# A change to a kernel

A Trainium2 kernel in raw Bass. Each change is traced through the code before it is run; then its result is given, and at the end why.

## The inputs

From the reference program:

~~~python
kernel_name = 'mk_gnn_preln_d4_gnn_r32_43f6e4'
~~~

The reference program's inputs, by name, type and shape:

~~~text
x: float32 [1250, 128]
src: int32 [21250]
dst: int32 [21250]
edge_attr_16: float32 [21250, 16]
edge_weight1: float32 [21250, 1]
L0_gnn_batch_num: int32 [8]
L0_gnn_W1: float32 [128, 128]
L0_gnn_W2: float32 [128, 128]
L0_gnn_Wo: float32 [128, 128]
L0_gnn_Wn: float32 [128, 128]
L0_gnn_gamma: float32 [128]
L0_gnn_beta: float32 [128]
L1_gnn_W_w: float32 [128, 128]
L1_gnn_W_b: float32 [128]
L1_gnn_a_w: float32 [4, 64]
L1_gnn_a_b: float32 [4]
L2_gnn_weights: float32 [5, 128, 256]
L2_gnn_atts: float32 [5, 2, 256]
L2_gnn_biases: float32 [5, 128]
L2_gnn_edge_ws: float32 [5, 256, 16]
L2_gnn_edge_bs: float32 [5, 256]
L3_gnn_W_in: float32 [128, 128]
L3_gnn_b_in: float32 [128]
L3_gnn_W1: float32 [128, 256]
L3_gnn_b1: float32 [256]
L3_gnn_W2: float32 [256, 128]
L3_gnn_b2: float32 [128]
L3_gnn_clearance: float32 [1]
~~~

## The kernel

This version passes the check below. Parts that the changes do not touch are left out, as marked.

~~~python
from contextlib import ExitStack
import concourse.bass as bass
from concourse import mybir
F32 = mybir.dt.float32
BF16 = mybir.dt.bfloat16
F16 = mybir.dt.float16
I32 = mybir.dt.int32
ALU = mybir.AluOpType
ACT = mybir.ActivationFunctionType
AX_X = mybir.AxisListType.X
P = 128
BIG = 1.0e30
# ... lines 13 to 16 left out
HALF = 64
RING = 6
PAIR = 3
GROUP = 4
LANES = 8
HOTS = 8
STEP = 145
PER_BANK = 3
# ... lines 25 to 27 left out
    def step(self, ins):
        self.n += 1
        ins.then_inc(self.done, 1)
        self.eng.wait_ge(self.done, self.start + self.n)
# ... lines 32 to 34 left out
    def take(self, shape, dt=F32):
# ... lines 36 to 61 left out
def graph_kernel(nc, a, out):
    N, D = a["x"].shape
    E = a["src"].shape[0]
    T = -(-N // P)
    LAST = N - (T - 1) * P
    NP = T * P
# ... lines 68 to 70 left out
    UE = -(-(UF + 1) // 10) * 10
    UC = UE + UN
    assert 0 < ODD < P and UC % 10 == 0
    USED = (EA + T * (P - 1)) // P
# ... lines 75 to 77 left out
    NCH = G * GC
    assert CH <= NCH and CH % 2 == 0
    H1, F1 = a["L1_gnn_a_w"].shape[0], a["L1_gnn_a_w"].shape[1] // 2
# ... lines 81 to 84 left out
    AT = H2 * NA + 1
    HEAD = 2048
    SLOTS = 84
    REGION = 3 * 512
    KEYS = T * T
# ... lines 90 to 97 left out
    with ctx:
        def sb(name, shape, dt=F32):
            return ctx.enter_context(nc.sbuf_tensor(name, shape, dt))
        ps = ctx.enter_context(nc.psum_tensor("ps", [P, 4096], F32))
        lane = sb("lane", [P, P])
        lane16 = sb("lane16", [P, P], BF16)
        part = sb("part", [P, 1])
# ... lines 105 to 123 left out
        hT = sb("hT", [P, NP])
# ... lines 125 to 127 left out
        NB = NP // HALF
# ... lines 129 to 131 left out
        arena = sb("arena", [P, max(W0 + 2 * T * HF2, (3 * T + 2 * H1 + 8) * NP)], BF16)
        onehotT = arena[:, 0:H0]
        blockmask = arena[:, H0:H0 + NCH * 2 * NB].rearrange("p (c s b) -> p c s b", s=2, b=NB)
        wide = arena[:, W0:W0 + 2 * T * HF2].bitcast(F32).rearrange("p (t f) -> p t f", t=T)
# ... lines 136 to 139 left out
        scratch = sb("scratch", [P, 5300])
# ... lines 141 to 147 left out
        w1x = sb("w1x", [P, D + 2 * H1])
# ... lines 149 to 151 left out
        bias1 = sb("bias1", [P, D + 2 * H1])
        ab1 = sb("ab1", [P, H1])
# ... lines 154 to 156 left out
        g.nc, g.a, g.out, g.N, g.D, g.T = nc, a, out, N, D, T
        g.LAST, g.NP, g.E, g.EA, g.UE = LAST, NP, E, EA, UE
        g.UN, g.UC, g.CH, g.G, g.GC, g.NCH = UN, UC, CH, G, GC, NCH
        g.H1, g.F1, g.H2, g.F2, g.L, g.HF2 = H1, F1, H2, F2, L, HF2
        g.HID, g.STEPS, g.DT, g.AT, g.HEAD, g.table = HID, STEPS, DT, AT, HEAD, table
        g.sorted_d, g.ps, g.lane, g.lane16, g.part = sorted_d, ps, lane, lane16, part
# ... lines 163 to 168 left out
        g.hT, g.wide, g.small, g.stat, g.rec, g.arena, g.onehotT = hT, wide, small, stat, rec, arena, onehotT
        g.blockmask, g.idx, g.scratch = blockmask, idx, scratch
        g.carry_in, g.carry_on, g.reset, g.unreal, g.logits, g.attr_part = carry_in, carry_on, reset, unreal, logits, attr_part
        g.w0, g.w1x, g.w2x, g.ew, g.attr_vec, g.bias1, g.ab1 = w0, w1x, w2x, ew, attr_vec, bias1, ab1
# ... lines 173 to 190 left out
def constants(g):
    nc = g.nc
    made, split, xin, beyond = g.sem("const_made"), g.sem("const_dve"), g.sem("x_loaded"), g.sem("beyond_rows")
    T, LAST, NP = g.T, g.LAST, g.NP
    with nc.Block(name="constants") as block:
        @block.gpsimd
        def _(pool):
            pool.iota(g.lane[:], [[1, P]], base=1, channel_multiplier=0, allow_small_or_imprecise_dtypes=True)
            pool.iota(g.lane16[:], [[1, P]], base=1, channel_multiplier=0, allow_small_or_imprecise_dtypes=True)
            pool.iota(g.part[:], [[0, 1]], base=1, channel_multiplier=1, allow_small_or_imprecise_dtypes=True)
            pool.iota(g.tens[:], [[1, T]], base=0, channel_multiplier=0, allow_small_or_imprecise_dtypes=True)
            pool.iota(g.nodeid[:], [[1, NP]], base=0, channel_multiplier=0, allow_small_or_imprecise_dtypes=True)
            pool.iota(g.chunkid[:], [[1, g.NC2]], base=0, channel_multiplier=0,
                      allow_small_or_imprecise_dtypes=True).then_inc(made, 1)
        @block.vector
        def _(dve):
            dve.memset(g.x[:, T - 1, :], 0.0).then_inc(split, 1)
# ... lines 208 to 211 left out
            dve.wait_ge(made, 1)
            for out, op in ((g.ident, ALU.is_equal), (g.ident16, ALU.is_equal), (g.identb, ALU.is_equal),
                            (g.upper, ALU.is_gt), (g.upper16, ALU.is_gt), (g.lower, ALU.is_lt)):
                dve.tensor_scalar(out[:], g.lane[:], g.part[:, 0:1], None, op)
            for n, rows in enumerate((g.NC2, g.NCH)):
                dve.tensor_scalar(g.small[:, 0, n:n + 1], g.part[:], float(P * rows - 1), None, ALU.add).then_inc(beyond, 1)
            dve.wait_ge(beyond, 2)
            for n in range(2):
                dve.scalar_tensor_tensor(g.spill[:, n:n + 1], g.part[:], float(g.ODD), g.small[:, 0, n:n + 1], ALU.is_gt, ALU.mult)
        @block.sync
        def _(sp):
            sp.dma_start(g.x[:, 0:T - 1, :], g.a["x"][0:(T - 1) * P, :].rearrange("(t p) d -> p t d", p=P)).then_inc(xin, 16)
            sp.wait_ge(split, 1)
            sp.dma_start(g.x[0:LAST, T - 1, :], g.a["x"][(T - 1) * P:, :]).then_inc(xin, 16)
            sp.wait_ge(xin, 32)
def prologue(g):
    with g.nc.Block(name="prologue") as block:
        load_edges(g, block)
        pair_places(g, block)
        loaded = load_weights(g, block)
        edge_places(g, block)
        move_edges(g, block)
        fold_weights(g, block, loaded)
        copied = node_norm(g, "n0", block)
# ... lines 236 to 242 stand in the diff
def load_edges(g, block):
    a, UE, UN, UC = g.a, g.UE, g.UN, g.UC
    g.s_ends, g.s_w, g.s_attr, g.s_self = g.sem("ends_loaded"), g.sem("w_loaded"), g.sem("attr_loaded"), g.sem("self_loops")
    g.s_zero, g.s_zero2 = g.sem("edges_zeroed"), g.sem("pairs_zeroed")
    lot = Lot(g.arena[:, 25600:51200])
# ... lines 248 to 251 left out
    flat = g.attr_part[:].rearrange("p c q -> p (c q)")
    g.rec2 = flat[:, 0:g.NC2 * PAIR].rearrange("p (c k) -> p c k", k=PAIR)
    g.pair_in = flat[:, g.NC2 * PAIR:(g.NC2 + UE) * PAIR].rearrange("p (c k) -> p c k", k=PAIR)
    UF, whole = g.UF, P * g.UF
    @block.sync
    def _(sp):
# ... lines 258 to 260 left out
        for side, name in ((1, "dst"), (0, "src")):
            sp.dma_start(g.ends_i[0:g.ODD, side, UF:UF + 1], a[name][whole:].unsqueeze(1)).then_inc(g.s_ends, 16)
# ... lines 263 to 279 left out
def pair_places(g, block):
    nc, UE, T, NC2, KEYS = g.nc, g.UE, g.T, g.NC2, g.KEYS
# ... lines 282 to 294 left out
    parts = lot.take([P, 2, UE])
# ... lines 296 to 301 left out
    lines = lot.take([2, UE, KEYS], BF16)
# ... lines 303 to 307 left out
    which = lot.take([P, 3])
    pos = g.idx[:, 1, :]
    bank = [g.ps[:, 512 * k:512 * k + 512] for k in range(8)]
    count, n_chunks, first, end = bank[0][0:KEYS, 0:UE], small[0:KEYS, 0:1], small[0:KEYS, 1:2], small[0:KEYS, 2:3]
    @block.vector
    def _(dve):
        c = Chain(dve, q["dve"])
        dve.memset(g.rec2, 0.0).then_inc(g.s_zero2, 1)
        for n, (at, step) in enumerate(((0, 1), (T // 2 - 1, T // 2), (T - 1, T))):
# ... lines 317 to 323 left out
        for k in range(BATCHES):
            cols = slice(k * B, (k + 1) * B)
            dve.tensor_tensor(hot[0:P, cols, :], g.nodeid[0:P, 0:KEYS].unsqueeze(1).broadcast_to([P, B, KEYS]),
                              key[0:P, cols].unsqueeze(2).broadcast_to([P, B, KEYS]), ALU.is_equal).then_inc(q["hot"], 1)
# ... lines 328 to 348 left out
        dve.tensor_copy(parts[0:KEYS, 1, :], low_i[0:KEYS]).then_inc(q["split"], 1)
# ... lines 350 to 364 left out
        for k in range(BATCHES):
# ... lines 366 to 369 left out
            dve.tensor_reduce(picks[0:P, k * B:(k + 1) * B], prod[0:P, k % 2], AX_X, ALU.add).then_inc(q["picked"], 1)
# ... lines 371 to 383 left out
    def _(pe):
        for k in range(BATCHES):
            pe.wait_ge(q["hot"], k + 1)
            for col in range(k * B, (k + 1) * B):
                mm = pe.matmul(count[:, col:col + 1], hot[0:P, col, :], g.ones16[0:P, 0:1], start=True, stop=True)
        mm.then_inc(q["counted"], 1)
        pe.wait_ge(q["total"], 1)
        pe.matmul(bank[1][0:KEYS, 0:1], g.upper[0:KEYS, 0:KEYS], n_chunks, start=True, stop=True).then_inc(q["first"], 1)
        pe.wait_ge(q["split"], 1)
# ... lines 393 to 410 left out
    def _(sp):
        sp.wait_ge(q["apart"], 1)
        for w in range(2):
            for n in range(2):
                sp.dma_start(lines[w:w + 1, n * HALVES:(n + 1) * HALVES, :], apart[0:HALVES, w, n, :]).then_inc(q["rows_here"], 16)
# ... lines 416 to 427 left out
def edge_places(g, block):
    nc = g.nc
    UC, UE, T, NCH = g.UC, g.UE, g.T, g.NCH
# ... lines 431 to 440 left out
    def sb(name, shape, dt=F32):
# ... lines 442 to 447 left out
    before = sb("before", [P, UC, 2, T], BF16)
# ... lines 449 to 462 left out
    bank = [g.ps[:, 512 * k:512 * k + 512] for k in range(8)]
# ... lines 464 to 533 left out
    def _(pe):
        pe.sem_inc(s_cnt, 2)
        with pe.Fori(0, PAIRS) as i:
            for u in range(2):
# ... lines 538 to 542 left out
                for k in range(B):
                    mm = pe.matmul(bank[4 + u][:, k * T:(k + 1) * T], hot[0:P, u, k, :],
                                   dhi[0:P, bass.ds((2 * i + u) * B + k, 1), :].rearrange("p o t -> p (o t)"), start=True, stop=True)
                mm.then_inc(s_cnt, 1)
# ... lines 547 to 552 left out
        with pe.Fori(0, PAIRS) as i:
            for u in range(2):
                pe.wait_ge(s_dst16, 2 * i + u + 1)
                pe.wait_ge(s_rank, 2 * i + u + 1)
                for k in range(B):
# ... lines 558 to 561 left out
                    mm = pe.matmul(bank[2 + 3 * u + k // 4][0:P, (k % 4) * P:(k % 4 + 1) * P],
                                   dst16[0:P, u, k:k + 1].broadcast_to([P, P]), g.ident16[0:P, 0:P],
                                   start=True, stop=True)
                mm.then_inc(s_look, 1)
# ... lines 566 to 593 left out
def pair_sums(g, block, W):
    nc, T, NP, NC2 = g.nc, g.T, g.NP, g.NC2
    HALF_ROW = T // 2 * P
    REGION, USED = g.REGION, 2 * HALF_ROW
# ... lines 598 to 600 left out
    g.evicted, g.region_free, g.spilled = g.sem("pairs_evicted"), g.sem("pairs_region_free"), g.sem("counts_spilled")
    C = g.C = g.arena[:, 0:2 * T * NP].bitcast(F32).rearrange("p (t n) -> p t n", t=T)
# ... lines 603 to 612 left out
    def _(dve):
        dve.wait_ge(q["loaded"], 16)
        for k in range(NC2 // GROUP):
# ... lines 616 to 618 left out
            wide = [P, GROUP, P]
# ... lines 620 to 651 left out
    def _(act):
        act.sem_inc(g.region_free, 2)
        for r in range(2 * T):
# ... lines 655 to 659 left out
            found = g.ps[:, at:at + USED].rearrange("p (s k n) -> p s k n", k=2, n=P)
            for k, into in enumerate((W, C)):
                act.copy(into[:, t, half * HALF_ROW:(half + 1) * HALF_ROW].rearrange("p (s n) -> p s n", n=P),
                         found[:, :, k, :]).then_inc(g.evicted, 1)
            act.wait_ge(g.evicted, 2 * r + 2)
            act.copy(g.ps[:, at:at + USED], g.zerob[:, 0:1].broadcast_to([P, USED])).then_inc(g.region_free, 1)
def sorted_views(g, block, settled):
# ... lines 667 to 669 left out
    NB = g.NP // HALF
# ... lines 671 to 674 left out
    bank = [g.ps[:, 512 * k:512 * k + 512] for k in range(8)]
# ... lines 676 to 698 left out
    def _(dve):
# ... lines 700 to 709 left out
        empty = near[:, 0, :]
        c.step(dve.tensor_scalar(empty, rec[:, :, R_REAL], 0.0, g.part[:, 0:1], ALU.is_equal, ALU.mult))
        dve.tensor_tensor(g.idx[:, 0, :], empty, rec[:, :, R_SRC], ALU.add).then_inc(g.sources, 1)
# ... lines 713 to 749 left out
        for way, own, nxt, edge in ((fwd, slice(1, P), slice(0, P - 1), 0), (bwd, slice(0, P - 1), slice(1, P), P - 1)):
# ... lines 751 to 775 left out
    def _(pe):
# ... lines 777 to 782 left out
        for side in range(2):
            mm = pe.matmul(bank[7][0:4, side * NCH:(side + 1) * NCH], ends[:, side, :], dstf, start=True, stop=True)
        mm.then_inc(s_near, 1)
# ... lines 786 to 820 left out
def first_gathers(g, block):
    T, D, SLOTS = g.T, g.D, g.SLOTS
# ... lines 823 to 842 left out
def load_weights(g, block):
    a, D, L, H1, F1, H2, F2, HF2, AT = g.a, g.D, g.L, g.H1, g.F1, g.H2, g.F2, g.HF2, g.AT
    s_in, s_dve, s_ewn, s_turn, s_v, s_col = (g.sem(f"wts_{n}") for n in ("loaded", "dve", "edge", "turned", "v", "columns"))
    bank = [g.ps[:, 512 * k:512 * k + 512] for k in range(8)]
# ... lines 847 to 853 left out
    NR = 2 * L * H2 + 4
    count = lot.take([P, 1], I32)
    LOADS = 19
# ... lines 857 to 881 left out
def fold_weights(g, block, w):
    D, L, H1, H2, HF2, AT, NR, LOADS = g.D, g.L, g.H1, g.H2, g.HF2, g.AT, w.NR, w.LOADS
    s_in, s_dve, s_ewn, s_turn, s_v, s_col = w.s_in, w.s_dve, w.s_ewn, w.s_turn, w.s_v, w.s_col
    att, a1, ewn, attj, rows, count = w.att, w.a1, w.ewn, w.attj, w.rows, w.count
    bank = [g.ps[:, 512 * k:512 * k + 512] for k in range(8)]
    prod = w.prod
    @block.vector
    def _(dve):
# ... lines 890 to 894 left out
        for src, folded, vec in ((g.w1x, g.w1x, a1), (g.bias1, g.bias1, a1)):
            for side in range(2):
                c.step(dve.tensor_tensor(prod[:, 0:D].rearrange("p (h f) -> p h f", h=H1),
                                         src[:, 0:D].rearrange("p (h f) -> p h f", h=H1),
                                         vec.rearrange("p (h s f) -> p h s f", h=H1, s=2)[:, :, side, :], ALU.mult))
                c.step(dve.tensor_reduce(folded[:, D + side * H1:D + (side + 1) * H1],
                                         prod[:, 0:D].rearrange("p (h f) -> p h f", h=H1), AX_X, ALU.add))
        for l in range(L):
            for side in range(2):
                at = (l * 2 + side) % 4 * HF2
                part = prod[:, at:at + HF2].rearrange("p (h f) -> p h f", h=H2)
                c.step(dve.tensor_tensor(part, g.w2x[:, l, 0:HF2].rearrange("p (h f) -> p h f", h=H2),
                                         att.rearrange("p (l h s f) -> p l h s f", l=L, h=H2, s=2)[:, l, :, side, :], ALU.mult))
                c.step(dve.tensor_reduce(g.w2x[:, l, HF2 + side * H2:HF2 + (side + 1) * H2], part, AX_X, ALU.add))
# ... lines 909 to 918 left out
    def _(pe):
# ... lines 920 to 924 left out
            tr = pe.transpose(bank[l // 4][0:AT - 1, (l % 4) * D:(l % 4) * D + D],
                              ewn[:, l].rearrange("p h k -> p (h k)"), g.ident[:])
        tr.then_inc(s_turn, 1)
        for l in range(L):
            for hd in range(H2):
# ... lines 930 to 936 stand in the diff
    g.h_made = s_h
    st = g.stat
    @block.vector
    def _(dve):
        c = Chain(dve, s_dve)
        wide = [P, T, D]
        c.step(dve.tensor_reduce(st[:, 0, :], g.x[:], AX_X, ALU.add))
        c.step(dve.tensor_scalar(st[:, 1, :], st[:, 0, :], 1.0 / D, None, ALU.mult))
        c.step(dve.tensor_tensor(g.h[:], g.x[:], st[:, 1, :].unsqueeze(2).broadcast_to(wide), ALU.subtract))
        c.step(dve.tensor_tensor(g.wide[:, :, 0:D], g.h[:], g.h[:], ALU.mult))
        c.step(dve.tensor_reduce(st[:, 2, :], g.wide[:, :, 0:D], AX_X, ALU.add))
        dve.tensor_scalar(st[:, 2, :], st[:, 2, :], 1.0 / D, 1.0e-5, ALU.mult, ALU.add).then_inc(s_var, 1)
        dve.wait_ge(s_std, 1)
        c.step(dve.reciprocal(st[:, 1, :], st[:, 3, :]))
        dve.scalar_tensor_tensor(g.h[:], g.h[:], 0.0, st[:, 1, :].unsqueeze(2).broadcast_to(wide), ALU.max, ALU.mult).then_inc(s_h, 1)
    @block.scalar
# ... lines 953 to 958 stand in the diff
        pe.wait_ge(s_h, 1)
        turn_nodes(g, pe, s_turn)
    return s_back
def turn_nodes(g, pe, turned, banks=0):
    for t in range(g.T):
# ... lines 964 to 966 left out
def turn_copies(g, act, turned, copied):
    for n, at in enumerate(range(0, g.NP, 512)):
        act.wait_ge(turned, n + 1)
        to = min(at + 512, g.NP)
        act.copy(g.hT[:, at:to], g.ps[:, at:to]).then_inc(copied, 1)
def halves(g):
    return [(at, min(at + 512, g.NP)) for at in range(0, g.NP, 512)]
def block0(g, block, hT_in):
    nc, T, D, N, NP = g.nc, g.T, g.D, g.N, g.NP
    bank = [g.ps[:, 512 * k:512 * k + 512] for k in range(8)]
    flat = g.wide.rearrange("p t f -> p (t f)")
    l1T, h2T = flat[:, 0:NP], flat[:, NP:2 * NP]
    s_mm, s_sc, s_act, s_h2, s_h2c, s_h2t = (g.sem(f"b0_{n}") for n in
                                            ("hidden", "scaled", "leaky", "h2", "h2_copied", "h2_turned"))
    @block.tensor
    def _(pe):
        for n, (p, q) in enumerate(halves(g)):
            pe.wait_ge(hT_in, n + 1)
            if n == 0:
                pe.wait_ge(hT_in, 3)
            pe.matmul(bank[n][:, 0:q - p], g.w0[:, 0, :], g.hT[:, p:q], start=True, stop=True).then_inc(s_mm, 1)
        for n, (p, q) in enumerate(halves(g)):
            pe.wait_ge(s_act, n + 1)
            for t in range(p // P, q // P):
                mm = pe.matmul(bank[3 + n][:, t * P - p:t * P - p + P], l1T[:, t * P:(t + 1) * P], g.w0[:, 1, :],
                               start=True, stop=True)
            mm.then_inc(s_h2, 1)
        for n, (p, q) in enumerate(halves(g)):
            pe.matmul(bank[n][:, 0:q - p], g.w0[:, 1, :], l1T[:, p:q], start=True, stop=True).then_inc(s_h2, 1)
    @block.scalar
    def _(act):
        for n, (p, q) in enumerate(halves(g)):
            act.wait_ge(s_mm, n + 1)
            act.activation(l1T[:, p:q], bank[n][:, 0:q - p], ACT.Copy, scale=0.01).then_inc(s_sc, 1)
        for n, (p, q) in enumerate(halves(g)):
            act.wait_ge(s_h2, n + 4)
            act.copy(h2T[:, p:q], bank[n][:, 0:q - p]).then_inc(s_h2t, 1)
    @block.vector
    def _(dve):
        for n, (p, q) in enumerate(halves(g)):
            dve.wait_ge(s_sc, n + 1)
            dve.tensor_tensor(l1T[:, p:q], bank[n][:, 0:q - p], l1T[:, p:q], ALU.max).then_inc(s_act, 1)
        for n, (p, q) in enumerate(halves(g)):
            dve.wait_ge(s_h2, n + 1)
            dve.tensor_copy(g.h[:, p // P:q // P, :].rearrange("p t d -> p (t d)"), bank[3 + n][:, 0:q - p]).then_inc(s_h2c, 1)
    g.b0_copied, g.b0_turned, g.h2T, g.l1T = s_h2c, s_h2t, h2T, l1T
    return g.arena[:, 2 * T * NP:4 * T * NP].bitcast(F32).rearrange("p (t n) -> p t n", t=T)
def block0_sums(g, block, W):
    nc, T, D, N, NP = g.nc, g.T, g.D, g.N, g.NP
    bank = [g.ps[:, 512 * k:512 * k + 512] for k in range(8)]
    h2T, l1T = g.h2T, g.l1T
    g.masked = g.sem("no_edges_marked")
    s_block = g.sem("no_edges_turned")
    C, mask = g.C, g.arena[:, 2 * T * NP:3 * T * NP]
    g.no_edge = mask.rearrange("p (t n) -> p t n", t=T)
    PER = 2
    pairs = [(t, s) for t in range(T) for s in range(t + 1, T)]
    quads = [range(t, min(t + 4, T)) for t in range(0, T, 4)]
# ... lines 1025 to 1031 stand in the diff
        return [(t, t) for t in quads[u - (UNITS - len(quads))]]
    def mark(pe, lo, hi):
        for u in range(lo, hi):
            if u >= 2:
                pe.wait_ge(g.masked, T + u - 1)
            for k, (t, s) in enumerate(unit(u)):
                tr = pe.transpose(bank[6 + u % 2][:, k * P:(k + 1) * P], C[:, t, s * P:(s + 1) * P], g.ident[:])
            tr.then_inc(s_block, 1)
    def marked(act, lo, hi):
        for u in range(lo, hi):
            act.wait_ge(s_block, u + 1)
            blocks = unit(u)
            if blocks[0][0] == blocks[0][1]:
                at, step, n = blocks[0][0] * (NP + P), NP + P, len(blocks)
                last = act.copy(whole[:, at:at + n * step].rearrange("p (k e) -> p k e", k=n)[:, :, 0:P],
                                bank[6 + u % 2][:, 0:n * P].rearrange("p (k e) -> p k e", k=n))
            for k in range(0, len(blocks) if blocks[0][0] != blocks[0][1] else 0, 2):
                t, s = blocks[k + 1]
                at, step = t * NP + s * P, (s - t) * (NP - P)
                last = act.copy(whole[:, at:at + 2 * step].rearrange("p (k e) -> p k e", k=2)[:, :, 0:P],
                                bank[6 + u % 2][:, k * P:(k + 2) * P].rearrange("p (k e) -> p k e", k=2))
            last.then_inc(g.masked, 1)
    def empty(act, lo, hi):
        for t in range(lo, hi):
            act.activation(g.no_edge[:, t, :], C[:, t, :], ACT.Relu, scale=-BIG, bias=g.far[:, 0:1]).then_inc(g.masked, 1)
    s_sum = g.sem("b0_summed")
    @block.tensor
    def _(pe):
        pe.wait_ge(g.region_free, 2 + 2 * T)
        for n, (p, q) in enumerate(halves(g)):
            for t in range(T):
                mm = pe.matmul(bank[n][:, 0:q - p], g.h[:, t, :], W[:, t, p:q], start=t == 0, stop=t == T - 1)
            mm.then_inc(s_sum, 1)
    s_xn, s_out, s_dve, s_sq, s_std, s_norm, s_turn = (g.sem(f"b0_{n}") for n in
                                                       ("xn", "out", "dve", "var", "std", "normed", "turned"))
    s_sc2 = g.sem("b0_xn_scaled")
    lot = Lot(g.scratch[:].bitcast(BF16))
    xnT, oT, sq = lot.take([P, NP]), lot.take([P, NP]), l1T
# ... lines 1070 to 1084 stand in the diff
            pe.matmul(bank[3 + n][:, 0:q - p], g.w0[:, 2, :], h2T[:, p:q], start=True, stop=False)
            pe.wait_ge(s_xn, n + 1)
            pe.matmul(bank[3 + n][:, 0:q - p], g.w0[:, 3, :], xnT[:, p:q], start=False, stop=True).then_inc(s_out, 1)
        mark(pe, 0, FIRST)
        pe.wait_ge(s_norm, 1)
        for t in range(T):
            w = P if t < T - 1 else g.LAST
# ... lines 1092 to 1094 left out
        mark(pe, FIRST, UNITS)
    @block.vector
    def _(dve):
        c = Chain(dve, s_dve)
        for n, (p, q) in enumerate(halves(g)):
# ... lines 1100 to 1104 left out
        for n, (p, q) in enumerate(halves(g)):
# ... lines 1106 to 1108 left out
        c.step(dve.tensor_reduce(k[:, 0:1], oT[:, 0:N], AX_X, ALU.add))
# ... lines 1110 to 1112 left out
        c.step(dve.tensor_reduce(k[:, 2:3], sq[:, 0:N], AX_X, ALU.add))
# ... lines 1114 to 1141 left out
def attention(g, block, name, H, F, weights_, bias, logit_terms, ahead=0, last_layer=False):
    nc, T, D, CH, NCH, G, GC = g.nc, g.T, g.D, g.CH, g.NCH, g.G, g.GC
    HF, S = H * F, 2 * H
    NB = g.NP // HALF
    CB = 12 // H
    WIDTH = CB * H * 2 * NB
# ... lines 1148 to 1151 left out
    SLOTS = g.SLOTS
    bank = [g.ps[:, 512 * k:512 * k + 512] for k in range(8)]
# ... lines 1154 to 1157 left out
    got, before = g.got, list(g.gathered)
# ... lines 1159 to 1170 left out
    masked = lot.take([P, 2, WIDTH])
# ... lines 1172 to 1181 left out
    def _(pe):
        pe.wait_ge(q["folded"], 1)
        for b in range(NB):
            for on in (0, HALF):
                mm = pe.matmul(bank[6][on:on + HALF, b * S:(b + 1) * S], g.hT[:, b * HALF:(b + 1) * HALF],
                               folded, start=True, stop=True)
        mm.then_inc(q["scores"], 1)
# ... lines 1189 to 1194 left out
        pe.sem_inc(q["masked"], 2)
        pe.sem_inc(q["reduced"], 2)
        pe.wait_ge(q["split"], 1)
        with pe.Fori(0, GROUPS // 2) as i:
            for u in range(2):
                pe.wait_ge(q["masked"], 2 * i + u + 1)
                for k in range(CB):
                    c = (2 * i + u) * CB + k
                    for part in range(3):
                        mm = pe.matmul(bank[4 + u][:, k * H * 2 * NB:(k + 1) * H * 2 * NB], g.onehotT[:, bass.ds(c * P, P)],
                                       scores[:, part].rearrange("p h s b -> p (h s b)"), start=part == 0, stop=part == 2)
                mm.then_inc(q["looked"], 1)
# ... lines 1207 to 1229 left out
        for r in range(0, CH, 2 * RING):
# ... lines 1231 to 1234 left out
            for c in range(r, r + n):
# ... lines 1236 to 1239 left out
                if raw:
                    landed(pe, c)
                    pe.wait_ge(q["act_side"], c // RING + 1)
                    for hd in range(H):
                        mm = pe.matmul(g.ps[:, bass.ds(at + hd * g.HEAD, STEP)], hot[:, c % HOTS, hd, :], ring[:, c % SLOTS, :],
                                       start=False, stop=True, skip_group_check=True)
                else:
                    pe.wait_ge(q["act_side"], c + 1)
                    mm = pe.matmul(g.ps[:, bass.ds(at, HF + H)], hot[:, c % HOTS, 0, :], msg[:, c % HOTS, :],
                                   start=False, stop=True, skip_group_check=True)
                mm.then_inc(q["summed"], 1)
    @block.vector
    def _(dve):
# ... lines 1253 to 1256 left out
        found = bank[6][:, 0:NB * S].rearrange("p (b s) -> p b s", b=NB)
# ... lines 1258 to 1272 left out
        last.then_inc(q["split"], 1)
        if not raw:
            for t in range(T):
                dve.wait_ge(q["rows"], t + 1)
                dve.tensor_tensor(g.wide[:, t, 0:HF], rows[t % 4][:, 0:HF], bias[:, 0:HF], ALU.add).then_inc(q["rows_copied"], 1)
        with dve.Fori(0, GROUPS // 2) as i:
            for u in range(2):
# ... lines 1280 to 1282 left out
                dve.tensor_tensor(masked[:, u, :].rearrange("p (c h w) -> p c h w", c=CB, h=H),
                                  bank[4 + u][:, 0:WIDTH].rearrange("p (c h w) -> p c h w", c=CB, h=H),
                                  g.blockmask[:, chunks].rearrange("p c s b -> p c (s b)").unsqueeze(2).broadcast_to([P, CB, H, 2 * NB]),
                                  ALU.mult).then_inc(q["masked"], 1)
            for u in range(2):
                chunks = bass.ds((2 * i + u) * CB, CB)
                dve.wait_ge(q["masked"], 2 * i + u + 3)
                dve.tensor_reduce(lg[:, chunks, 0:H], masked[:, u, :].rearrange("p (c h w) -> p c h w", c=CB, h=H),
                                  AX_X, ALU.add).then_inc(q["reduced"], 1)
# ... lines 1292 to 1295 left out
        dve.tensor_tensor(ls, ls, g.unreal[:].unsqueeze(2).broadcast_to([P, NCH, H]), ALU.add).then_inc(q["logits"], 1)
# ... lines 1297 to 1336 left out
        for ch in range(CH):
# ... lines 1338 to 1345 left out
            else:
                dve.tensor_scalar(hot[:, k, 0, :], g.lane[:], g.rec[:, ch, R_DLO:R_DLO + 1], None, ALU.is_equal)
                landed(dve, ch)
                dve.tensor_tensor(msg[:, k, 0:HF].rearrange("p (h f) -> p h f", h=H),
                                  ring[:, ch % SLOTS, 0:HF].rearrange("p (h f) -> p h f", h=H),
                                  lg[:, ch, 0:H].unsqueeze(2).broadcast_to([P, H, F]), ALU.mult).then_inc(q["hots"], 1)
# ... lines 1352 to 1374 left out
    def _(sp):
        if last_layer:
            sp.wait_ge(q["shifted"], 1)
            sp.dma_start(g.arena[:, 0:2 * T * g.NP].bitcast(F32), g.counts_d).then_inc(g.counts_back, 16)
# ... lines 1379 to 1389 left out
def block1(g, block, hT_in):
    nc, T, D, N, NP, H, F = g.nc, g.T, g.D, g.N, g.NP, g.H1, g.F1
    FX = F + 1
    BUFS = 4
    PER = 3
    PAIRS = H * T // 2
# ... lines 1396 to 1402 stand in the diff
    C, mask = g.C, g.no_edge
    flat = g.arena[:, 3 * T * NP:].bitcast(F32)
    line = flat[:, 0:H * NP].rearrange("p (h n) -> p h n", h=H)
    own_row = flat[:, H * NP:2 * H * NP].rearrange("p (h n) -> p h n", h=H)
    spare = g.attr_part[:].rearrange("p c q -> p (c q)")
    lot = Lot(g.scratch[:].bitcast(BF16))
    ring = [lot.take([P, NP]), lot.take([P, NP]), spare[:, 0:NP], g.hT[:]]
    assert len(ring) == BUFS
    keys = lot.take([P, T, H, FX])
    score, parts = lot.take([P, T, 2 * H]), lot.take([P, 2, T, H])
    most, own, rest = (lot.take([P, H, T]) for _ in range(3))
    own_bias = lot.take([P, H])
    left = lot.take([P, 2, T])
    which = lot.take([P, T], BF16)
# ... lines 1417 to 1420 left out
    assert K1 <= P
    def place(t, h):
        at = t // PER * 512 + (t % PER) * H * FX + h * FX
# ... lines 1424 to 1434 left out
    assert H == 4
    @block.sync
    def _(sp):
        sp.wait_ge(q["looped"], 1)
        sp.dma_start(g.counts_d, C.rearrange("p t n -> p (t n)")).then_inc(g.spilled, 16)
# ... lines 1440 to 1449 stand in the diff
            for n, (p, e) in enumerate(halves(g)):
                if k:
                    pe.wait_ge(q["line_copied"], 3 * k - 3 + n + 1)
# ... lines 1453 to 1461 stand in the diff
        def turn_rest(h):
            pe.wait_ge(q["split"], h + 1)
            pe.transpose(rest_rows, thirds, g.identb[:]).then_inc(q["rest_turned"], 1)
        def add_rest(u):
            h, s = unit(u)
            if s == 0:
                pe.wait_ge(q["rest_spread"], h + 1)
            pe.wait_ge(q["above"], u + 1)
            moved = spread[h % 2].rearrange("p t e -> p (t e)")
            for n, (p, e) in enumerate(halves(g)):
                mm = pe.matmul(exponent(u)[:, p:e], g.ones16[K0:K1, 0:P], moved[K0:K1, p:e], start=False, stop=True, skip_group_check=True)
            mm.then_inc(q["added"], 1)
        def sum_keys(u, n):
# ... lines 1475 to 1477 left out
            if s == 0 and h:
                pe.wait_ge(q["sums_copied"], 3 * (h - 1) + n + 1)
            into, row, p, e = SUMS[n]
            mm = pe.matmul(into[row:row + FX, 0:e - p], keys[:, s, h, :], ring[u % BUFS][:, p:e], start=s == 0, stop=s == T - 1,
                           skip_group_check=True)
# ... lines 1483 to 1489 stand in the diff
        turn_rest(0)
        add_rest(0)
        add_rest(1)
        for k in range(PAIRS + 1):
            h, own_pair = divmod(k, OWN_PAIRS)
            if own_pair == OWN_PAIRS - 1 and h < H - 1:
                turn_rest(h + 1)
# ... lines 1497 to 1514 left out
    def _(act):
        for k, (kind, h) in enumerate(LINES):
            row = (own_row if kind else line)[:, h]
            if k == 1:
                act.wait_ge(q["own_bias"], 1)
            bias = own_bias[:, h:h + 1] if kind else g.bias1[:, D + H + h:D + H + h + 1]
            for n, (p, e) in enumerate(halves(g)):
                act.wait_ge(q["lines"], 3 * k + n + 1)
                act.activation(row[:, p:e], bank[4 + n][:, 0:e - p], ACT.Identity, bias=bias).then_inc(q["line_copied"], 1)
        def above(u):
# ... lines 1525 to 1527 left out
            act.activation(exponent(u), own_row[:, h], ACT.Relu, scale=0.8, bias=parts[:, 0, s, h:h + 1]).then_inc(q["above"], 1)
        def raised(u):
            h, s = unit(u)
            act.wait_ge(q["added"], u + 1)
            act.activation(exponent(u), exponent(u), ACT.Exp, bias=parts[:, 1, s, h:h + 1]).then_inc(q["exps"], 1)
        def keep_sums(h):
            act.wait_ge(q["used"], T * (h + 1))
            for into, row, p, e in SUMS:
                act.copy(line[0:FX, h, p:e], into[row:row + FX, 0:e - p]).then_inc(q["sums_copied"], 1)
        act.wait_ge(q["cleared"], 1)
        above(0)
        above(1)
        for k in range(PAIRS):
            raised(2 * k)
            raised(2 * k + 1)
            if k % OWN_PAIRS == 1 and k > OWN_PAIRS:
                keep_sums(k // OWN_PAIRS - 1)
            if k < PAIRS - 1:
                above(2 * k + 2)
                above(2 * k + 3)
        keep_sums(H - 1)
    @block.vector
    def _(dve):
        c = Chain(dve, q["dve"])
# ... lines 1552 to 1569 stand in the diff
            dve.tensor_tensor_reduce(junk, line[:, h], mask[:, t, :], 1.0, -BIG, ALU.subtract, ALU.max,
                                     most[:, h, t:t + 1]).then_inc(q["found"], 1)
        def shifts(h):
            dve.wait_ge(q["found"], (h + 1) * T)
            c.step(dve.tensor_tensor(most[:, h], most[:, h], score[:, :, H + h], ALU.max))
            c.step(dve.tensor_tensor(most[:, h], most[:, h], own[:, h], ALU.add))
            c.step(dve.scalar_tensor_tensor(most[:, h], most[:, h], 0.2, most[:, h], ALU.mult, ALU.max))
            c.step(dve.scalar_tensor_tensor(rest[:, h], own[:, h], 0.2, most[:, h], ALU.mult, ALU.subtract))
            c.step(dve.tensor_copy(thirds[:, 0:T], rest[:, h]))
            c.step(dve.tensor_tensor(left[:, 0], rest[:, h], thirds[:, 0:T], ALU.subtract))
            c.step(dve.tensor_copy(thirds[:, T:2 * T], left[:, 0]))
            c.step(dve.tensor_tensor(left[:, 1], left[:, 0], thirds[:, T:2 * T], ALU.subtract))
            dve.tensor_copy(thirds[:, 2 * T:3 * T], left[:, 1]).then_inc(q["split"], 1)
        def spread_rest(h):
            dve.wait_ge(q["rest_turned"], h + 1)
# ... lines 1585 to 1598 stand in the diff
            h, own_pair = divmod(k, OWN_PAIRS)
            for u in (2 * k, 2 * k + 1):
                dve.wait_ge(q["exps"], u + 1)
                if u >= BUFS:
                    dve.wait_ge(q["used"], u - BUFS + 1)
                dve.scalar_tensor_tensor(ring[u % BUFS], exponent(u), 1.0, C[:, u % T, :], ALU.min, ALU.mult).then_inc(q["weights"], 1)
            if h < H - 1 and own_pair < len(LARGEST):
                at = sum(LARGEST[:own_pair])
                for t in range(at, at + LARGEST[own_pair]):
                    largest(h + 1, t)
# ... lines 1609 to 1613 left out
        full = T // PER * PER
        over = T - full
        groups = [(0, full, g.ps[:, 0:full // PER * 512].rearrange("p (b e) -> p b e", e=512)[:, :, 0:PER * H * FX]),
                  (full, T, g.ps[:, full // PER * 512:full // PER * 512 + over * H * FX].rearrange("p (b e) -> p b e", b=1))]
        den = most.rearrange("p h t -> p (h t)")
        for p, e, sums in groups:
            b = sums.shape[1]
            last = dve.tensor_scalar(den[:, p * H:e * H].rearrange("p (b k) -> p b k", b=b),
                                     sums.rearrange("p b (k w) -> p b k w", w=FX)[:, :, :, F], 1.0e-30, None, ALU.max)
# ... lines 1623 to 1625 left out
        for p, e, sums in groups:
            b = sums.shape[1]
            k = (e - p) * H // b
            last = dve.tensor_tensor(nodes[:, p * D:e * D].rearrange("p (b k f) -> p b k f", b=b, f=F),
                                     sums.rearrange("p b (k w) -> p b k w", w=FX)[:, :, :, 0:F],
                                     den[:, p * H:e * H].rearrange("p (b k) -> p b k", b=b).unsqueeze(3).broadcast_to([P, b, k, F]), ALU.mult)
        c.step(last)
        c.step(dve.tensor_tensor(g.x[:], g.x[:], g.h[:], ALU.add))
def block2(g):
    nc, T, D, L, H, F, AT = g.nc, g.T, g.D, g.L, g.H2, g.F2, g.AT
    HF = H * F
    bank = [g.ps[:, 512 * k:512 * k + 512] for k in range(8)]
    trios = [(n, n * PER_BANK, min((n + 1) * PER_BANK, T)) for n in range(-(-T // PER_BANK))]
    homes = [(n + 4 * hd, PER_BANK * D) for n, p, e in trios if e - p == PER_BANK for hd in range(H)]
# ... lines 1640 to 1644 left out
    for l in range(L):
        w_l = g.w2x[:, l, :]
        with nc.Block(name=f"b2_{l}") as block:
# ... lines 1648 to 1657 left out
            def _(dve):
# ... lines 1659 to 1673 left out
                for n, p, e in trios:
                    for hd in range(H):
                        found = bank[n + 4 * hd][:, 0:(e - p) * STEP].rearrange("p (k w) -> p k w", w=STEP)[:, :, 0:D]
                        dve.tensor_tensor(mean[:, p:e, hd, :], found, den[:, hd, p:e].unsqueeze(2).broadcast_to([P, e - p, D]),
                                          ALU.mult).then_inc(q["means"], 1)
                for n, p, e in trios:
                    dve.wait_ge(q["out"], n + 1)
                    dve.tensor_scalar(g.hT[:, p * P:e * P], bank[n][:, 0:(e - p) * P], g.floor2[:, l:l + 1], None,
                                      ALU.max).then_inc(q["hT"], 1)
            @block.tensor
            def _(pe):
# ... lines 1685 to 1705 left out
                def turn_back(n):
                    p, e = trios[n][1:]
                    pe.wait_ge(q["hT"], n + 1)
# ... lines 1709 to 1757 left out
def block3(g):
    nc, a, T, D, NP, HID, DT = g.nc, g.a, g.T, g.D, g.NP, g.HID, g.DT
    bank = [g.ps[:, 512 * k:512 * k + 512] for k in range(8)]
    flat = g.arena[:, 0:2 * g.H0]
    C = flat[:, 0:2 * T * NP].bitcast(F32).rearrange("p (t n) -> p t n", t=T)
# ... lines 1763 to 1813 left out
    parts = halves(g)
    cols = [(p, min(e, g.N)) for p, e in parts]
    with nc.Block(name="b3_steps") as block:
        @block.tensor
        def _(pe):
            for n, (p, e) in enumerate(parts):
                for t in range(p // P, e // P):
                    mm = pe.matmul(bank[5 + n][:, t * P - p:t * P - p + P], g.hT[:, t * P:(t + 1) * P], w_in, start=True, stop=True)
                mm.then_inc(q["start"], 1)
            def gather(i, n):
                p, e = cols[n]
                for s_ in range(T):
                    if n == 0 and s_ % 4 == 0:
                        pe.wait_ge(q["h"], 3 * i + s_ // 4 + 1)
                    mm = pe.matmul(bank[n][:, 0:e - p], g.h[:, s_, :], C[:, s_, p:e], start=s_ == 0, stop=s_ == T - 1)
                mm.then_inc(q["agg"], 1)
            def hidden(i, n):
# ... lines 1831 to 1833 left out
                for k in range(2):
                    mm = pe.matmul(bank[3 + k][:, 0:e - p], w1[:, k * P:(k + 1) * P], aggT[:, p:e], start=True, stop=True)
                mm.then_inc(q["z"], 1)
            def output(i, n):
                p, e = parts[n]
                pe.wait_ge(q["gelu"], 3 * i + n + 2)
                for t in range(p // P, e // P):
                    for k in range(2):
                        mm = pe.matmul(bank[5 + n][:, t * P - p:t * P - p + P], zT[:, k, t * P:(t + 1) * P], w2[:, k, :],
                                       start=k == 0, stop=k == 1)
                mm.then_inc(q["out"], 1)
# ... lines 1845 to 1914 left out
        def _(sp):
            sp.wait_ge(q["dve"], 1)
            sp.dma_start(g.out[0:(T - 1) * P, :].rearrange("(t p) d -> p t d", p=P), g.x[:, 0:T - 1, :]).then_inc(q["done"], 16)
            sp.dma_start(g.out[(T - 1) * P:, :], g.x[0:g.LAST, T - 1, :]).then_inc(q["done"], 16)
# ... lines 1919 to 1938 left out
~~~

## The check

Each version is built for the chip and then run in the instruction-level simulator with its race detector on. The run must end, and the outputs must be finite and agree with the reference within bounds. A version can fail by a data race, a semaphore race, a deadlock, NaN or inf, wrong values, a read of memory that it has not written, or a refusal by the build. The simulator fills memory that was never written with NaN and refuses most reads of bytes that still belong to an earlier tile.

## Change 1, to the kernel above

~~~diff
--- before.py
+++ after.py
@@ -236,7 +236,7 @@
         W = block0(g, block, copied)
         pair_sums(g, block, W)
         block0_sums(g, block, W)
-        block1(g, block, node_norm(g, "n1", block))
+        block1(g, block, node_norm(g, "n1", block, g.turn_rest))
         settled = node_norm(g, "n2", block)
         sorted_views(g, block, settled)
         first_gathers(g, block)
@@ -930,7 +930,7 @@
                 mm = pe.matmul(bank[2][0:NA, l * H2 + hd:l * H2 + hd + 1], ewn[:, l, hd, :], attj[:, l, hd:hd + 1],
                                start=True, stop=True)
         mm.then_inc(s_v, 1)
-def node_norm(g, name, block):
+def node_norm(g, name, block, meanwhile=None):
     nc, T, D = g.nc, g.T, g.D
     s_dve, s_var, s_std, s_h, s_turn = (g.sem(f"{name}_{n}") for n in ("dve", "var", "std", "h", "turned"))
     s_back = g.sem(f"{name}_copied")
@@ -953,6 +953,8 @@
     def _(act):
         act.wait_ge(s_var, 1)
         act.activation(st[:, 3, :], st[:, 2, :], ACT.Sqrt).then_inc(s_std, 1)
+        if meanwhile:
+            meanwhile(act)
         turn_copies(g, act, s_turn, s_back)
     @block.tensor
     def _(pe):
@@ -1025,7 +1027,7 @@
     whole = g.arena[:].bitcast(F32)
     UNITS = -(-len(pairs) // PER) + len(quads)
     g.BLOCKS = T + UNITS
-    FIRST = 2
+    FIRST, LAST = 12, UNITS - 7
     def unit(u):
         if u < UNITS - len(quads):
             return [two for pair in pairs[u * PER:(u + 1) * PER] for two in (pair[::-1], pair)]
@@ -1070,15 +1072,17 @@
     k = lot.take([P, 8])
     @block.scalar
     def _(act):
+        act.wait_ge(g.evicted, 4 * T)
+        empty(act, 0, T)
         for n, (p, q) in enumerate(halves(g)):
             act.wait_ge(s_sum, n + 1)
             act.activation(xnT[:, p:q], bank[n][:, 0:q - p], ACT.Copy, scale=0.01).then_inc(s_sc2, 1)
-        empty(act, 0, T // 2)
+        act.wait_ge(g.masked, T)
+        marked(act, 0, FIRST)
         act.wait_ge(s_sq, 1)
         act.activation(k[:, 4:5], k[:, 3:4], ACT.Sqrt).then_inc(s_std, 1)
-        empty(act, T // 2, T)
-        act.wait_ge(g.masked, T)
-        marked(act, 0, UNITS)
+        marked(act, FIRST, LAST)
+    g.turn_rest = lambda act: marked(act, LAST, UNITS)
     @block.tensor
     def _(pe):
         for n, (p, q) in enumerate(halves(g)):
@@ -1396,7 +1400,10 @@
     OWN_PAIRS = T // 2
     LARGEST = (3, 3, 2, 2)
     assert T % 2 == 0 and sum(LARGEST) == T and len(LARGEST) < OWN_PAIRS
-    names = ("dve", "looped", "own_bias", "small_scores", "keys", "keys_copied", "lines", "line_copied", "found", "split", "rest_turned", "rest_spread",
+    KEYED = D + 2 * H
+    trios = [(n, n * PER, min((n + 1) * PER, T)) for n in range(-(-T // PER))]
+    assert PER * KEYED <= 512 and len(trios) <= 4
+    names = ("dve", "looped", "scored", "own_bias", "keys", "keys_copied", "lines", "line_copied", "found", "split", "rest_turned", "rest_spread",
              "cleared", "above", "added", "exps", "weights", "used", "sums_copied", "sums_turned")
     q = {n: g.sem(f"b1_{n}") for n in names}
     bank = [g.ps[:, 512 * k:512 * k + 512] for k in range(8)]
@@ -1440,10 +1447,6 @@
     @block.tensor
     def _(pe):
         pe.wait_ge(hT_in, 3)
-        pe.wait_ge(g.masked, g.BLOCKS)
-        for t in range(T):
-            mm = pe.matmul(bank[7][:, t * 2 * H:(t + 1) * 2 * H], g.hT[:, t * P:(t + 1) * P], g.w1x[:, D:D + 2 * H], start=True, stop=True)
-        mm.then_inc(q["small_scores"], 1)
         def node_line(k):
             kind, h = LINES[k]
             col = D + h if kind else D + H + h
@@ -1453,9 +1456,9 @@
                 pe.matmul(bank[4 + n][:, 0:e - p], g.w1x[:, col:col + 1].broadcast_to([P, P]), g.hT[:, p:e],
                           start=True, stop=True).then_inc(q["lines"], 1)
         node_line(0)
-        for n, (p, e) in enumerate(halves(g)):
-            for t in range(p // P, e // P):
-                mm = pe.matmul(bank[n][:, t * P - p:t * P - p + P], g.hT[:, t * P:(t + 1) * P], g.w1x[:, 0:D], start=True, stop=True)
+        for n, p, e in trios:
+            for t in range(p, e):
+                mm = pe.matmul(bank[n][:, (t - p) * KEYED:(t - p + 1) * KEYED], g.hT[:, t * P:(t + 1) * P], g.w1x[:], start=True, stop=True)
             mm.then_inc(q["keys"], 1)
         for k in range(1, len(LINES)):
             node_line(k)
@@ -1483,7 +1486,7 @@
             if n == 2:
                 mm.then_inc(q["used"], 1)
         pe.wait_ge(q["line_copied"], 3 * len(LINES))
-        pe.wait_ge(q["keys_copied"], 3)
+        pe.wait_ge(q["keys_copied"], len(trios))
         for b in range(6):
             mm = pe.matmul(bank[b], g.zerob[:, 0:P], g.zerob[:], start=True, stop=True, skip_group_check=True)
         mm.then_inc(q["cleared"], 1)
@@ -1552,18 +1555,6 @@
         dve.tensor_tensor(own_bias, g.bias1[:, D:D + H], g.ab1[:], ALU.add).then_inc(q["own_bias"], 1)
         dve.memset(keys[:, :, :, F:FX], 1.0)
         c.step(dve.tensor_reduce(which, g.identb[:, K0:K1].rearrange("p (k t) -> p t k", k=3), AX_X, ALU.max))
-        dve.wait_ge(q["small_scores"], 1)
-        c.step(dve.tensor_tensor(score, bank[7][:, 0:T * 2 * H].rearrange("p (t s) -> p t s", t=T),
-                                 g.bias1[:, D:D + 2 * H].unsqueeze(1).broadcast_to([P, T, 2 * H]), ALU.add))
-        for k, part in enumerate((0.8, 0.2)):
-            dve.tensor_scalar(parts[:, k], score[:, :, H:2 * H], part, None, ALU.mult)
-        c.step(dve.tensor_tensor(own.rearrange("p h t -> p t h"), score[:, :, 0:H], g.ab1[:].unsqueeze(1).broadcast_to([P, T, H]), ALU.add))
-        for n, (p, e) in enumerate(halves(g)):
-            dve.wait_ge(q["keys"], n + 1)
-            w = (e - p) // P
-            dve.tensor_tensor(keys[:, p // P:e // P, :, 0:F], bank[n][:, 0:e - p].rearrange("p (t h f) -> p t h f", t=w, h=H),
-                              g.bias1[:, 0:D].rearrange("p (h f) -> p h f", h=H).unsqueeze(1).broadcast_to([P, w, H, F]),
-                              ALU.add).then_inc(q["keys_copied"], 1)
         def largest(h, t):
             dve.wait_ge(q["line_copied"], line_ready(0, h))
             dve.wait_ge(q["found"], h * T + t)
@@ -1585,14 +1576,28 @@
             shape = [K1 - K0, T, P]
             dve.tensor_tensor(spread[h % 2][K0:K1], rest_rows.unsqueeze(1).broadcast_to(shape),
                               which[K0:K1].unsqueeze(2).broadcast_to(shape), ALU.mult).then_inc(q["rest_spread"], 1)
-        dve.wait_ge(g.masked, T)
-        for t in range(T):
-            largest(0, t)
         dve.wait_ge(g.masked, g.BLOCKS)
         for t in range(T):
             at = C[:, t, t * P:(t + 1) * P]
             last = dve.tensor_tensor(at, at, g.ident[:], ALU.add)
         last.then_inc(q["looped"], 1)
+        AHEAD = 4
+        for t in range(AHEAD):
+            largest(0, t)
+        for n, p, e in trios:
+            dve.wait_ge(q["keys"], n + 1)
+            made = bank[n][:, 0:(e - p) * KEYED].rearrange("p (t w) -> p t w", w=KEYED)
+            dve.tensor_tensor(score[:, p:e], made[:, :, D:KEYED],
+                              g.bias1[:, D:KEYED].unsqueeze(1).broadcast_to([P, e - p, 2 * H]), ALU.add).then_inc(q["scored"], 1)
+            dve.tensor_tensor(keys[:, p:e, :, 0:F], made[:, :, 0:D].rearrange("p t (h f) -> p t h f", h=H),
+                              g.bias1[:, 0:D].rearrange("p (h f) -> p h f", h=H).unsqueeze(1).broadcast_to([P, e - p, H, F]),
+                              ALU.add).then_inc(q["keys_copied"], 1)
+        dve.wait_ge(q["scored"], len(trios))
+        for k, part in enumerate((0.8, 0.2)):
+            dve.tensor_scalar(parts[:, k], score[:, :, H:2 * H], part, None, ALU.mult)
+        c.step(dve.tensor_tensor(own.rearrange("p h t -> p t h"), score[:, :, 0:H], g.ab1[:].unsqueeze(1).broadcast_to([P, T, H]), ALU.add))
+        for t in range(AHEAD, T):
+            largest(0, t)
         shifts(0)
         spread_rest(0)
         for k in range(PAIRS):
~~~

### Trace

1. The hunks, in diff order.
- `block1(g, block, node_norm(g, "n1", block, g.turn_rest))`: passes a callback into the second norm.
- `node_norm(..., meanwhile=None)`: new parameter.
- In its scalar part, `meanwhile(act)` runs after the Sqrt and before `turn_copies`. It touches banks 6 and 7, C, and `g.masked`.
- `FIRST, LAST = 12, UNITS - 7`: changes how the transpose units split.
- `block0_sums` scalar: `act.wait_ge(g.evicted, 4 * T)` and `empty(act, 0, T)` now come before the `s_sum` loop. `marked` is cut into three ranges.
- `block1` names: `scored` replaces `small_scores`; `KEYED` and `trios` are added.
- `block1` PE: the `g.masked` wait and the bank 7 matmuls are removed. Keys and scores are made together in banks 0 to 3. The clearing waits for `keys_copied` at `len(trios)`.
- `block1` DVE: score and key evictions move after the self-loops, and the `largest(0, t)` calls are split 4 and 6.

2. Sizes. `sum(LARGEST) == T` gives T = 10. `NP = T * P` = 1280. `halves` gives (0,512), (512,1024), (1024,1280), so 3 parts. There are 45 `pairs` and 3 `quads`, so UNITS = 23 + 3 = 26, LAST = 19 and BLOCKS = 36. `g.w0` multiplies onto 128 rows and `g.ident[:]` serves D-wide transposes, so D = 128. With `assert H == 4`, KEYED = 136.

3. Does the split of the units deadlock? PE runs `mark(pe, 0, 12)`, which for u >= 2 waits `g.masked` at T + u - 1. For u = 2 that is 11 (unit 0 copied); for u = 11 it is 20 (unit 9 copied). ACT runs `marked(act, 0, 12)` before waiting on `s_sq`, and needs only `s_block` at u + 1. The PE output matmuls come before `mark(pe, 0, FIRST)`, and the scaled xn they depend on is released by ACT in the earlier loop. No cycle there.

4. For the tail, PE runs units 12 to 25 after the normed transposes. Unit 21 waits for masked 30, which is 10 empties plus units 0 to 19. ACT has done units up to 18 and does unit 19 only after n1's `s_var`. That comes from DVE, whose input is the node transposes issued on PE ahead of `mark(pe, FIRST, UNITS)`. DVE then waits only for `s_std`, which ACT gives before `meanwhile`. PE finishes unit 25 and then waits for `s_h`. The chain has no loop. `g.masked` is incremented by ACT alone and ends at 10 + 26 = 36.

5. Now the moved `empty(act, 0, T)`. It executes `act.activation(g.no_edge[:, t, :], C[:, t, :], ACT.Relu, scale=-BIG, ...)`. The read of C is covered: `pair_sums` makes 2 evictions per r over 2T trips, 40 in all, and the new wait is `4 * T` = 40. C is complete.

6. What bytes does the write hit? `mask = g.arena[:, 2 * T * NP:3 * T * NP]` is arena bf16 elements 25600 to 38400. Who else holds them? `block0` ends with `return g.arena[:, 2 * T * NP:4 * T * NP].bitcast(F32).rearrange("p (t n) -> p t n", t=T)`. The prologue binds that as `W`, so W covers elements 25600 to 51200. One row W[:, t, :] is 1280 fp32 = 2560 bf16 elements, so the mask lies exactly on W[:, 0:5, :]. `no_edge[:, 0, :]` is elements 25600 to 26880, the first 640 fp32 of W[:, 0, :].

7. Is W still needed then? The PE part reads `pe.matmul(bank[n][:, 0:q - p], g.h[:, t, :], W[:, t, p:q], ...)` for n = 0, 1, 2 and t = 0 to 9, with `s_sum` incremented only at the end of each n. It starts on `pe.wait_ge(g.region_free, 2 + 2 * T)` = 22. That value comes from two initial increments and the 20 zeroing copies on ACT in `pair_sums`.

8. Does any printed wait make ACT hold `empty` until those reads end? ACT's last `pair_sums` instruction is the zeroing copy that brings `region_free` to 22. Next come `act.wait_ge(g.evicted, 40)`, already met by ACT's own copies, and the ten `empty` activations. The `s_sum` waits follow them. So PE's 30 matmuls and ACT's writes are released by the same event, with nothing between them. The Trainium skill's overview page says each engine has its own instruction stream and that engines synchronise only through semaphores.

9. Did the old order close this? There `empty(act, 0, T // 2)` stood after the loop that waits for `s_sum` at 1, 2 and 3. At 3 every W read had completed, because the increment sits on the last matmul of n = 2. The change removes exactly that ordering.

10. Middle trip: for n = 1, t = 0, PE reads W[:, 0, 512:1024], elements 26624 to 27648. `no_edge[:, 0, :]` reaches 26880 and `no_edge[:, 1, :]` covers 26880 to 28160. For n = 2, t = 4, PE reads elements 37888 to 38400, inside `no_edge[:, 9, :]`. The collision is therefore across all trips. An early write would also put huge-magnitude bf16 pairs into counts used by the sums, but the unordered access is met first.

11. Remaining places. The trio matmuls write at most 3 x 136 = 408 columns of a bank; the last trio, (3, 9, 10), writes 136 in bank 3. `node_line` uses banks 4, 5 and 6. Is bank 6 still being read by `marked`? ACT runs `marked(act, LAST, UNITS)` before `turn_copies`, and PE waits `hT_in` at 3, so the removed `g.masked` wait is covered by that chain. The self-loop additions wait for `g.masked` at 36, and `largest` comes after them, so the mask is finished.

12. `scored` counts to 4 and DVE waits for 4 before reading `score`. `parts` is now written after the `keys_copied` increments. PE clears once `keys_copied` is 4, and ACT's `above(0)` reads `parts[:, 0, ...]` after `cleared`. The old code made `parts` before `keys_copied`. Whether another wait inside `above` covers this lies in left-out lines, so it stays open and does not carry the verdict.

13. Weighing: the unit split and the bank reuse close. The write of `no_edge` over `W[:, 0:5, :]` while PE reads W has no ordering on any schedule, and it comes earliest, in `block0_sums`. The possible `parts` exposure is later and of the same kind. The forecast is that the race detector reports a data race between the ACT mask write and the PE read of W.

Verdict before the run: it fails with a data race (chance of passing: 3 in 100).

### Result

The version failed with a data race.

~~~text
RaceCondition: Single-core race (core 0)
READ(arena) without proper synchronization with prior op WRITE(arena) which is Activation instruction #179, but this READ is only synchronized with Activation instructions through #178.
Prior Instruction I-8420 : ACT Activation wait:S[pairs_evicted]>=40 out=[dt.bfloat16@arena_set+25600:[[58880, 128], [1, 1280]]] in=[dt.float32@arena_set:[[29440, 128], [1, 1280]], dt.float32@far_set:[[1, 128], [1, 1]], -1000000000000000000000000000000, 0] func=ActivationFunctionType.Relu  update:S[no_edges_marked]++1
Current Instruction I-8387 :  PE Matmult wait:S[pairs_region_free]>=22 out=[dt.float32@ps_set:[[4096, 128], [1, 512]]] in=[dt.float32@arena_set+12800:[[29440, 128], [1, 512]], dt.float32@h_sb_set:[[1280, 128], [1, 128]]] start_tensor_calc=True stop_tensor_calc=False tile_size=(128, 128) tile_position=(0, 0) 
~~~

## Trying a fix

Steps 6 to 9 found it: I-8420 is the `empty` write at bf16 25600, I-8387 the PE read of `W` at fp32 12800, the same byte. Every `empty` needs `s_sum` at 3. Step 12's `parts` likely races too, so `keys_copied` should count its two writes.

~~~diff
--- before.py
+++ after.py
@@ -1073,9 +1073,8 @@
     @block.scalar
     def _(act):
-        act.wait_ge(g.evicted, 4 * T)
-        empty(act, 0, T)
         for n, (p, q) in enumerate(halves(g)):
             act.wait_ge(s_sum, n + 1)
             act.activation(xnT[:, p:q], bank[n][:, 0:q - p], ACT.Copy, scale=0.01).then_inc(s_sc2, 1)
+        empty(act, 0, T)
         act.wait_ge(g.masked, T)
         marked(act, 0, FIRST)
@@ -1487,5 +1486,5 @@
                 mm.then_inc(q["used"], 1)
         pe.wait_ge(q["line_copied"], 3 * len(LINES))
-        pe.wait_ge(q["keys_copied"], len(trios))
+        pe.wait_ge(q["keys_copied"], len(trios) + 2)
         for b in range(6):
             mm = pe.matmul(bank[b], g.zerob[:, 0:P], g.zerob[:], start=True, stop=True, skip_group_check=True)
@@ -1595,5 +1594,5 @@
         dve.wait_ge(q["scored"], len(trios))
         for k, part in enumerate((0.8, 0.2)):
-            dve.tensor_scalar(parts[:, k], score[:, :, H:2 * H], part, None, ALU.mult)
+            dve.tensor_scalar(parts[:, k], score[:, :, H:2 * H], part, None, ALU.mult).then_inc(q["keys_copied"], 1)
         c.step(dve.tensor_tensor(own.rearrange("p h t -> p t h"), score[:, :, 0:H], g.ab1[:].unsqueeze(1).broadcast_to([P, T, H]), ALU.add))
         for t in range(AHEAD, T):
~~~

All ten mask writes now follow `s_sum` at 3, when the last read of `W` has completed; `C` is still covered by the wait for 40 in `pair_sums`. `keys_copied` reaches 4 + 2 = 6 before `cleared`, so `above(0)` finds `parts` finished. No DVE instruction before those increments waits for `cleared`, so no cycle appears. The remaining risk is a bank or buffer conflict in left-out lines, especially around the reordered `largest` calls. Chance of passing: 85 in 100.

The patched version passed the check.

The run confirms the order around the mask; the patched version was not run on a chip. The patch cures the race but gives up the early `empty` calls, and with them their overlap with the `W` sums. "Every `empty` needs `s_sum` at 3" is false: even rows cover columns 0 to 639 and need only 2. The `parts` guess rested on left-out lines, and no run tested that hunk alone.

## Why change 1 failed

The Trainium skill's overview gives the rule: engines synchronise only through semaphores, and unsynced access to the same memory is a real hazard. `act.wait_ge(g.evicted, 4 * T)` covers what the write takes in, not another engine's reads of the bytes it overwrites. Before the change, the loop over `s_sum` ahead of `empty` protected them. A chip could sum mask values in place of the values of `W` (not run).

The trace in hindsight. The forecast was right. Steps 6 to 9 decided it.

Step 8 is inexact in "released by the same event": the message shows the PE read waiting for `pairs_region_free` at 22 and the ACT write only for `pairs_evicted` at 40.

Step 10's "The collision is therefore across all trips" holds for the three trips of n but not for those of t: the mask covers only W[:, 0:5, :], so 15 of the 30 matmuls (t = 0 to 4 for each n) read its bytes. Its remark on "huge-magnitude bf16 pairs" leaned on `g.far`, whose fill is not printed. It also calls the overwritten values counts: they are those of `W`, while the printed lines give that name to `C` (`g.counts_d`).

Step 12 left `parts` open on left-out lines of `above`. No run settles that doubt. The patched version closes it by counting the two `parts` writes in `keys_copied`, which PE awaits at 6 before it raises `cleared`.

To carry over. When a write into an aliased arena is moved earlier, compute its byte range against every view still being read or written there, and check that each such access is ordered with the write, as well as the write's own inputs.
